# A change to a kernel

A Trainium2 kernel in raw Bass. Each change is traced through the code before it is run; then its result is given, and at the end why.

## The inputs

From the reference program:

~~~python
kernel_name = 'mk_adj_resnorm_d1_adj_r2_e8f7cf'
~~~

The reference program's inputs, by name, type and shape:

~~~text
x: float32 [32, 256, 384]
adj: float32 [32, 256, 256]
L0_gnn_wq: float32 [384, 384]
L0_gnn_bq: float32 [384]
L0_gnn_wk: float32 [384, 384]
L0_gnn_bk: float32 [384]
L0_gnn_wv: float32 [384, 384]
L0_gnn_bv: float32 [384]
L0_gnn_wo: float32 [384, 384]
L0_gnn_bo: float32 [384]
L0_gnn_w1: float32 [384, 1536]
L0_gnn_b1: float32 [1536]
L0_gnn_w2: float32 [1536, 384]
L0_gnn_b2: float32 [384]
L0_gnn_alpha1: float32 [384]
L0_gnn_gamma1: float32 [384]
L0_gnn_alpha2: float32 [384]
L0_gnn_gamma2: float32 [384]
~~~

## The kernel

This version passes the check below. Parts that the changes do not touch are left out, as marked.

~~~python
from contextlib import ExitStack
import concourse.bass as bass
from concourse import mybir
F32 = mybir.dt.float32
F32R = mybir.dt.float32r
ALU = mybir.AluOpType
ACT = mybir.ActivationFunctionType
P = 128
RMS_EPS = 1e-6
LN_EPS = 1e-5
def resnorm_kernel(nc, x, x_t, adj, wq, bq, wk, bk, wv, bv, wo, bo, w1, b1, w2, b2,
                   alpha1, gamma1, alpha2, gamma2, out):
    B, N, D = x.shape
    F = w1.shape[1]
    H = 8
    DH = D // H
    NPAIR = H // 2
    PW = 64 + DH
    KT = D // P
    FT = F // P
    BPB = 2
    TB = BPB * N
    NT = TB // P
    QT = N // P
    NBLK = B // BPB
    STEPS = H * BPB
    LAST = STEPS + 3
    SCALE = float(DH) ** -0.5
    QK0, VP, QKP = 2, NT, 2 * (NPAIR - 1)
    PROJ = QK0 + VP + QKP
# ... lines 31 to 34 left out
    with ExitStack() as ctx:
        cursor = [nc.sbuf_base + (-nc.sbuf_base) % 64]
        def put(name, shape, dt=F32, at=None):
            size = 4
            for n in shape[1:]:
                size *= n
            if at is None:
                at = cursor[0]
                cursor[0] += size + (-size) % 32
            return nc.alloc_sbuf_tensor_at(name, shape, dt, offset=at)
        def sem(name):
            return ctx.enter_context(nc.semaphore(name))
        wq_h, wq_l, wk_h, wk_l = [put(n, [P, KT, NPAIR * PW], F32R) for n in ("wq_h", "wq_l", "wk_h", "wk_l")]
        wv_h, wv_l = put("wv_h", [P, KT, D], F32R), put("wv_l", [P, KT, D], F32R)
        wo_h, wo_l = put("wo_h", [P, NPAIR, D], F32R), put("wo_l", [P, NPAIR, D], F32R)
# ... lines 50 to 53 left out
        ident = put("ident", [P, P])
# ... lines 55 to 62 left out
        nadj = put("nadj", [P, NT, N])
        xt_raw = put("xt_raw", [P, KT, TB])
        xt_h, xt_l = put("xt_h", [P, KT, TB], F32R), put("xt_l", [P, KT, TB], F32R)
        xb = put("xb", [P, NT, D])
        xg = put("xg", [P, 2, D])
        x1 = put("x1", [P, NT, D])
        junk = put("junk", [P, D])
        qh0, ql0, kh0, kl0 = [put(n, [P, TB], F32R) for n in ("qh0", "ql0", "kh0", "kl0")]
        over_ctx = cursor[0]
        ctx_h, ctx_l = put("ctx_h", [P, NPAIR, TB], F32R), put("ctx_l", [P, NPAIR, TB], F32R)
        g_h = put("g_h", [P, 4, TB], F32R, at=over_ctx)
        g_l = put("g_l", [P, 4, TB], F32R, at=over_ctx + 4 * TB * 4)
        over_att = cursor[0]
        qh1, ql1, kh1, kl1 = [put(n, [P, TB], F32R) for n in ("qh1", "ql1", "kh1", "kl1")]
        prob = put("prob", [P, 3, QT * N])
        pt_h, pt_l = put("pt_h", [P, 2, TB], F32R), put("pt_l", [P, 2, TB], F32R)
        row = TB * 4
        x1t_h = put("x1t_h", [P, KT, TB], F32R, at=over_att)
        x1t_l = put("x1t_l", [P, KT, TB], F32R, at=over_att + KT * row)
        tnh = put("tnh", [P, 2, TB], at=over_att + 2 * KT * row)
        sil = put("sil", [P, 2, TB], at=over_att + (2 * KT + 2) * row)
        STAGE = 1536
        stage = [put(f"stage{n}", [P, STAGE], at=over_ctx + n * STAGE * 4) for n in range(6)]
        qh, ql, kh, kl = (qh0, qh1), (ql0, ql1), (kh0, kh1), (kl0, kl1)
        psum = ctx.enter_context(nc.psum_tensor("psum", [P, 8, 512], F32))
        PROJ_BANK, SCORE_BANK, PT_BANK, CTX_BANK = (0, 1), (2, 3), (4, 5), (6, 7)
        WO_BANK = (2, 3, 4, 5)
        X1T_BANK = (6, 7, 2)
        F1_BANK = (2, 3)
        F2_BANK = (4, 5, 6, 7)
        NCHUNK = 10
        w_in = [sem(f"w_in{n}") for n in range(NCHUNK)]
# ... lines 95 to 102 left out
        const_done = sem("const_done")
        ident_done = sem("ident_done")
        scaled = sem("scaled")
        wh_done = sem("wh_done")
        wl_done = sem("wl_done")
        proj_done = sem("proj_done")
        sc_done = sem("sc_done")
        pt_done = sem("pt_done")
        av_done = sem("av_done")
        wo_done = sem("wo_done")
        x1t_done = sem("x1t_done")
# ... lines 114 to 120 left out
        sq1_done = sem("sq1_done")
# ... lines 122 to 127 left out
        max_done = sem("max_done")
        rec_done = sem("rec_done")
        pt_lo = sem("pt_lo")
        ctx_lo = sem("ctx_lo")
        t1_done = sem("t1_done")
        x1_done = sem("x1_done")
        x1t_lo = sem("x1t_lo")
# ... lines 135 to 141 left out
        xt_done = sem("xt_done")
# ... lines 143 to 154 left out
        def since(eng, semaphore, count):
            if not (isinstance(count, int) and count <= 0):
                eng.wait_ge(semaphore, count)
        chunks = [("wq", 0), ("wk", 0), ("wv", 0), ("wo", 0)] + [("w1", k) for k in range(KT)] \
            + [("w2", k) for k in range(FT // 4)]
        assert len(chunks) == NCHUNK
        def stage_of(c):
            return stage[c % len(stage)]
        def chunk_parts(c):
            name, k = chunks[c]
            s = stage_of(c)
            if name in ("wq", "wk"):
                h, l = (wq_h, wq_l) if name == "wq" else (wk_h, wk_l)
                parts = []
                for kk in range(KT):
                    for a in range(2):
                        src = s[:, kk * D:(kk + 1) * D].rearrange("p (r a d) -> p r a d", r=NPAIR, a=2)[:, :, a, :]
                        dst = [w[:, kk, :].rearrange("p (r c) -> p r c", r=NPAIR)[:, :, 64 * a:64 * a + DH]
                               for w in (h, l)]
                        parts.append((src, *dst))
                return parts
            if name == "wv":
                return [(s[:, 0:KT * D].rearrange("p (k n) -> p k n", k=KT), wv_h[:, :, :], wv_l[:, :, :])]
            if name == "wo":
                v = s[:, 0:NPAIR * D].rearrange("p (r n) -> p r n", r=NPAIR)
                return [(v[64 * a:64 * a + DH], wo_h[64 * a:64 * a + DH, :, :], wo_l[64 * a:64 * a + DH, :, :])
                        for a in range(2)]
            if name == "w1":
                return [(s[:, 0:F], w1_h[:, k, :], w1_l[:, k, :])]
            v = s[:, 0:4 * D].rearrange("p (g n) -> p g n", g=4)
            return [(v, w2_h[:, 4 * k:4 * k + 4, :], w2_l[:, 4 * k:4 * k + 4, :])]
        pair_biases = [(bq, nbq), (bk, bkc), (bv, bvc)]
        NCONST = 2 * len(pair_biases) + 2 + 6
        block = ctx.enter_context(nc.Block())
        @block.sync
        def _(sp):
            def load_chunk(c):
                name, k = chunks[c]
                s = stage_of(c)
                if c >= len(stage):
                    sp.wait_ge(wl_done, c - len(stage) + 1)
                if name in ("wq", "wk", "wv"):
                    w = {"wq": wq, "wk": wk, "wv": wv}[name]
                    sp.dma_start(s[:, 0:KT * D].rearrange("p (k n) -> p k n", k=KT),
                                 w.rearrange("(k p) n -> p k n", p=P)).then_inc(w_in[c], 16)
                elif name == "wo":
                    v = s[:, 0:NPAIR * D].rearrange("p (r n) -> p r n", r=NPAIR)
                    src = wo.rearrange("(r a d) n -> a d r n", r=NPAIR, a=2)
                    for a in range(2):
                        sp.dma_start(v[64 * a:64 * a + DH], src[a]).then_inc(w_in[c], 16)
                elif name == "w1":
                    sp.dma_start(s[:, 0:F], w1[k * P:(k + 1) * P, :]).then_inc(w_in[c], 16)
                else:
                    sp.dma_start(s[:, 0:4 * D].rearrange("p (g n) -> p g n", g=4),
                                 w2[4 * k * P:4 * (k + 1) * P, :].rearrange("(g p) n -> p g n", p=P)
                                 ).then_inc(w_in[c], 16)
            def load_xt(i, k):
                sp.dma_start(xt_raw[:, k, :], x_t[k * P:(k + 1) * P, bass.ds(i * TB, TB)]).then_inc(xt_in[k], 16)
            def load_adj(i):
                sp.dma_start(nadj[:, :, :], adj_v[:, bass.ds(i * NT, NT), :]).then_inc(adj_in, 16)
            def load_x(dst, i, t, arrived):
                sp.dma_start(dst, xf[bass.ds(i * TB + t * P, P), :]).then_inc(arrived, 16)
            def loads_and_stores(i, tail, more):
                if tail:
                    j = i - 1
                    for t in range(NT):
                        if t < 2:
                            sp.wait_ge(w_done, j * NT + t + 1)
                            load_x(xg[:, t, :], j, t + 2, xg_in[t])
                    for t in range(NT):
                        sp.wait_ge(out_done, j * NT + t + 1)
                        sp.dma_start(outf[bass.ds(j * TB + t * P, P), :], x1[:, t, :]).then_inc(out_dma[t], 16)
                for t in range(NT):
                    since(sp, t1_done, i * NT - NT + t + 1)
                    load_x(xb[:, t, :], i, t, xb_in[t])
                if more:
                    for k in range(KT):
                        sp.wait_ge(xt_done, i * KT + k + 1)
                        load_xt(i + 1, k)
                    sp.wait_ge(max_done, i * (STEPS * QT) + STEPS * QT)
                    load_adj(i + 1)
                for t in range(2):
                    since(sp, w_done, i * NT - NT + t + 3)
                    load_x(xg[:, t, :], i, t, xg_in[t])
            load_chunk(0)
            load_chunk(1)
            for k in range(KT):
                load_xt(0, k)
            load_chunk(2)
            sp.wait_ge(zero_done, 1)
            for dram, tile in pair_biases:
                src = dram.rearrange("(r a d) -> a d r", r=NPAIR, a=2)
# ... lines 247 to 250 left out
            for tile, dram in ((bo_bc, bo), (gb2_bc, gamma1), (a1_bc, alpha1), (a2_bc, alpha2),
                               (g2_bc, gamma2), (junk, b2)):
                sp.dma_start(tile[:, :], dram.partition_broadcast(P)).then_inc(const_in, 16)
            load_adj(0)
            for c in range(3, NCHUNK):
                load_chunk(c)
            loads_and_stores(0, tail=False, more=True)
            with sp.Fori(1, NBLK - 1) as i:
# ... lines 259 to 270 left out
        def _(pool):
# ... lines 272 to 283 left out
            def normalise(i, s):
                pool.wait_ge(rec_done, i * STEPS + s + 1)
                pool.sem_inc(pool_past, 1)
                for q in range(QT):
                    c = s * QT + q
                    last = pool.tensor_scalar(prob[:, s % 3, q * N:(q + 1) * N], prob[:, s % 3, q * N:(q + 1) * N],
                                              rrec[:, c:c + 1], 0.0, ALU.mult, ALU.add)
                last.then_inc(prob_done, 1)
            def add_xb(i, t):
                pool.wait_ge(xb_in[t], i * 16 + 16)
                pool.tensor_tensor(xb[:, t, :], xb[:, t, :], bo_bc[:, :], ALU.add).then_inc(xb_done, 1)
# ... lines 295 to 303 left out
            def norm1_root(i, t):
                pool.wait_ge(sq1_done, i * NT + t + 1)
                rsqrt_mean(ss1, ms1, r1, t, RMS_EPS, ms1_done, r1_done, i * NT + t + 1)
# ... lines 307 to 321 left out
            def tail_step(j, s):
                if s == 0:
                    norm2_root(j, 0)
                if s == 1:
                    norm2_root(j, 1)
                    norm2_root(j, 2)
                if s == 2:
                    norm2_root(j, 3)
                if s in (4, 5):
                    add_xg(j, s - 2)
                if s in (3, 4, 6, 7):
                    layer_mean(j, {3: 0, 4: 1, 6: 2, 7: 3}[s])
                if s in (4, 5, 7, 8):
                    layer_root(j, {4: 0, 5: 1, 7: 2, 8: 3}[s])
            def work(i, tail, more):
                for s in range(STEPS):
                    if tail:
                        tail_step(i - 1, s)
                    if 9 <= s < 9 + NT and s < 13:
                        add_xb(i, s - 9)
                    if more and s in (13, 14, 15):
                        split_xt(i + 1, s - 13)
                    normalise(i, s)
                for t in range(NT):
                    norm1_root(i, t)
                for t in range(NT):
                    add_b2(i, t)
                if more:
                    negate_adj(i + 1)
                for t in range(2):
                    add_xg(i, t)
# ... lines 353 to 372 left out
                tail_step(NBLK - 1, s)
        @block.scalar
        def _(act):
            def proj_high(n, bank, dst, bias=None):
                act.wait_ge(proj_done, n + 1)
                src = psum[0:dst.shape[0], bank, 0:dst.shape[1]]
                if bias is None:
                    act.activation(dst, src, ACT.Copy).then_inc(proj_h, 1)
                else:
                    act.activation(dst, src, ACT.Identity, bias=bias).then_inc(proj_h, 1)
            def qk_high(i, p, which):
                n = i * PROJ + (which if p == 0 else QK0 + VP + 2 * (p - 1) + which)
                since(act, sc_done, i * STEPS + 4 * (p - 1))
                proj_high(n, PROJ_BANK[which], (qh, kh)[which][p % 2][0:PW, :], (nbq, bkc)[which][0:PW, p:p + 1])
            def v_high(i, t):
                since(act, av_done, i * STEPS)
                proj_high(i * PROJ + QK0 + t, PROJ_BANK[t % 2], v_h[:, t, :])
            def exponentials(i, s):
                for q in range(QT):
                    c = s * QT + q
                    act.wait_ge(max_done, i * (STEPS * QT) + c + 1)
                    part = prob[:, s % 3, q * N:(q + 1) * N]
                    act.activation(part, part, ACT.Exp, bias=nmax[:, c:c + 1], scale=-1.0,
                                   accum_out=rsum[:, c:c + 1]).then_inc(exp_done, 1)
            def pt_high(i, s):
                act.wait_ge(pt_done, i * STEPS + s + 1)
                since(act, av_done, i * STEPS + s - 1)
                act.activation(pt_h[:, s % 2, :], psum[:, PT_BANK[s % 2], :], ACT.Copy).then_inc(pt_hi, 1)
            def ctx_high(i, hd):
                p, a = hd // 2, hd % 2
                m = 64 if a == 0 else DH
                act.wait_ge(av_done, i * STEPS + 2 * hd + 2)
                act.activation(ctx_h[64 * a:64 * a + m, p, :], psum[0:m, CTX_BANK[hd % 2], :], ACT.Identity,
                               bias=bvc[64 * a:64 * a + m, p:p + 1]).then_inc(ctx_hi, 1)
            def square1(i, t):
                act.wait_ge(t1_done, i * NT + t + 1)
                act.activation(psum[:, WO_BANK[t], 0:D], x1[:, t, :], ACT.Square,
                               accum_out=ss1[:, t:t + 1]).then_inc(sq1_done, 1)
            def x1t_high(i, k):
                act.wait_ge(x1t_done, i * KT + k + 1)
                act.activation(x1t_h[:, k, :], psum[:, X1T_BANK[k], :], ACT.Identity,
                               bias=g1c[:, k:k + 1]).then_inc(x1t_hi, 1)
            def silu_terms(i, f):
                act.wait_ge(f1_done, i * FT + f + 1)
                if f >= 2:
                    act.wait_ge(g_lo, i * FT + f - 1)
                src = psum[:, F1_BANK[f % 2], :]
                act.activation(tnh[:, f % 2, :], src, ACT.Tanh, bias=hb1[:, f:f + 1], scale=0.5)
                act.activation(sil[:, f % 2, :], src, ACT.Identity, bias=hb1[:, f:f + 1], scale=0.5)\
                    .then_inc(tz_done, 1)
            def hidden_high(i, f):
                act.wait_ge(g_done, i * FT + f + 1)
                if f >= 4:
                    act.wait_ge(f2_step, i * 8 + f - 3)
                act.activation(g_h[:, f % 4, :], sil[:, f % 2, :], ACT.Copy).then_inc(g_hi, 1)
# ... lines 428 to 436 left out
            def tail_step(j, s):
                if s == 0:
                    for t in range(NT):
                        square2(j, t)
                if s in (4, 5, 7, 8):
                    variance(j, {4: 0, 5: 1, 7: 2, 8: 3}[s])
            def work(i, tail, more):
                for s in range(LAST + 1):
                    if tail:
                        tail_step(i - 1, s)
                    p = s // 4 + 1
                    if p < NPAIR and s % 4 in (2, 3):
                        qk_high(i, p, s % 4 - 2)
                    if more and s in (17, 18):
                        qk_high(i + 1, 0, s - 17)
                    if s % 2 == 1 and 5 <= s <= LAST:
                        ctx_high(i, (s - 5) // 2)
                    if 2 <= s < STEPS + 2:
                        pt_high(i, s - 2)
                    if s < STEPS:
                        exponentials(i, s)
                for t in range(NT):
                    square1(i, t)
                if more:
                    for t in range(NT - 1):
                        v_high(i + 1, t)
                for k in range(KT):
                    x1t_high(i, k)
                if more:
                    v_high(i + 1, NT - 1)
                for f in range(FT):
                    silu_terms(i, f)
                    hidden_high(i, f)
            act.wait_ge(zero_done, 1)
            for c in range(NCHUNK):
                act.wait_ge(w_in[c], 32 if chunks[c][0] == "wo" else 16)
                if c == 0:
                    act.wait_ge(scaled, 1)
                for staged, high, _ in chunk_parts(c):
                    last = act.activation(high, staged, ACT.Copy)
                last.then_inc(wh_done, 1)
                if c == 2:
                    act.wait_ge(const_done, 1)
                    for which in range(2):
                        qk_high(0, 0, which)
                    for t in range(NT):
                        v_high(0, t)
            work(0, tail=False, more=True)
            with act.Fori(1, NBLK - 1) as i:
                work(i, tail=True, more=True)
# ... lines 487 to 490 left out
        def _(dve):
            def low(dst, src, bias, high, done):
                if bias is None:
                    dve.tensor_tensor(dst, src, high.bitcast(F32), ALU.subtract).then_inc(done, 1)
                else:
                    dve.scalar_tensor_tensor(out=dst, in0=src, scalar=bias, in1=high.bitcast(F32),
                                             op0=ALU.add, op1=ALU.subtract).then_inc(done, 1)
            def qk_low(i, p, which):
                n = i * PROJ + (which if p == 0 else QK0 + VP + 2 * (p - 1) + which)
                dve.wait_ge(proj_h, n + 1)
                low((ql, kl)[which][p % 2][0:PW, :], psum[0:PW, PROJ_BANK[which], :],
                    (nbq, bkc)[which][0:PW, p:p + 1], (qh, kh)[which][p % 2][0:PW, :], proj_l)
            def v_low(i, t):
                dve.wait_ge(proj_h, i * PROJ + QK0 + t + 1)
                low(v_l[:, t, :], psum[:, PROJ_BANK[t % 2], 0:D], None, v_h[:, t, :], proj_l)
            def maxima(i, s):
                dve.wait_ge(sc_done, i * STEPS + s + 1)
                since(dve, pt_done, i * STEPS + s - 2)
                if s == 0:
                    dve.wait_ge(nadj_done, i + 1)
                dve.sem_inc(dve_past, 1)
                b = s % BPB
                for q in range(QT):
                    c = s * QT + q
                    dve.tensor_tensor_reduce(prob[:, s % 3, q * N:(q + 1) * N],
                                             psum[:, SCORE_BANK[s % 2], q * N:(q + 1) * N],
                                             nadj[:, b * QT + q, :], 1.0, 3.0e38, ALU.add, ALU.min,
                                             nmax[:, c:c + 1]).then_inc(max_done, 1)
            def reciprocals(i, s):
                dve.wait_ge(exp_done, i * (STEPS * QT) + (s + 1) * QT)
                dve.reciprocal(rrec[:, s * QT:(s + 1) * QT], rsum[:, s * QT:(s + 1) * QT]).then_inc(rec_done, 1)
            def pt_low(i, s):
                dve.wait_ge(pt_hi, i * STEPS + s + 1)
                low(pt_l[:, s % 2, :], psum[:, PT_BANK[s % 2], :], None, pt_h[:, s % 2, :], pt_lo)
            def ctx_low(i, hd):
                p, a = hd // 2, hd % 2
                m = 64 if a == 0 else DH
                dve.wait_ge(ctx_hi, i * H + hd + 1)
                low(ctx_l[64 * a:64 * a + m, p, :], psum[0:m, CTX_BANK[hd % 2], :],
                    bvc[64 * a:64 * a + m, p:p + 1], ctx_h[64 * a:64 * a + m, p, :], ctx_lo)
            def residual1(i, t):
                dve.wait_ge(wo_done, i * NT + t + 1)
                dve.wait_ge(xb_done, i * NT + t + 1)
                since(dve, out_dma[t], i * 16)
                dve.tensor_tensor(x1[:, t, :], psum[:, WO_BANK[t], 0:D], xb[:, t, :], ALU.add).then_inc(t1_done, 1)
            def norm1(i, t):
                dve.wait_ge(r1_done, i * NT + t + 1)
                dve.scalar_tensor_tensor(out=x1[:, t, :], in0=x1[:, t, :], scalar=r1[:, t:t + 1], in1=a1_bc[:, :],
                                         op0=ALU.mult, op1=ALU.mult).then_inc(x1_done, 1)
            def x1t_low(i, k):
                dve.wait_ge(x1t_hi, i * KT + k + 1)
                low(x1t_l[:, k, :], psum[:, X1T_BANK[k], :], g1c[:, k:k + 1], x1t_h[:, k, :], x1t_lo)
            def hidden(i, f):
                dve.wait_ge(tz_done, i * FT + f + 1)
                dve.scalar_tensor_tensor(out=sil[:, f % 2, :], in0=tnh[:, f % 2, :], scalar=1.0, in1=sil[:, f % 2, :],
                                         op0=ALU.add, op1=ALU.mult).then_inc(g_done, 1)
                dve.wait_ge(g_hi, i * FT + f + 1)
                low(g_l[:, f % 4, :], sil[:, f % 2, :], None, g_h[:, f % 4, :], g_lo)
# ... lines 549 to 562 left out
            def tail_step(j, s):
                if s == 0:
                    for t in range(NT):
                        residual2(j, t)
                if s in (2, 3, 5, 6):
                    residual3(j, {2: 0, 3: 1, 5: 2, 6: 3}[s])
                if s in (5, 6, 8, 9):
                    layer_norm(j, {5: 0, 6: 1, 8: 2, 9: 3}[s])
            def work(i, tail, more):
                for s in range(LAST + 1):
                    if tail and s == 0:
                        tail_step(i - 1, s)
                    if s < STEPS:
                        maxima(i, s)
                    p = s // 4 + 1
                    if p < NPAIR and s % 4 in (2, 3):
                        qk_low(i, p, s % 4 - 2)
                    if more and s in (17, 18):
                        qk_low(i + 1, 0, s - 17)
                    if s % 2 == 1 and 5 <= s <= LAST:
                        ctx_low(i, (s - 5) // 2)
                    if 1 <= s <= STEPS:
                        reciprocals(i, s - 1)
                    if 2 <= s < STEPS + 2:
                        pt_low(i, s - 2)
                    if tail and s > 0:
                        tail_step(i - 1, s)
                for t in range(NT):
                    residual1(i, t)
                if more:
                    v_low(i + 1, 0)
                norm1(i, 0)
                norm1(i, 1)
                if more:
                    v_low(i + 1, 1)
                norm1(i, 2)
                norm1(i, 3)
                if more:
                    v_low(i + 1, 2)
                for k in range(KT):
                    x1t_low(i, k)
                if more:
                    v_low(i + 1, NT - 1)
                for f in range(FT):
                    hidden(i, f)
            for w in (nbq, bkc, bvc):
                last = dve.memset(w[:, :], 0.0)
            for w in (wq_h, wq_l, wk_h, wk_l, wo_h, wo_l):
                last = dve.memset(w[:, :, :].bitcast(F32), 0.0)
            last.then_inc(zero_done, 1)
            for c in range(NCHUNK):
                dve.wait_ge(wh_done, c + 1)
                for staged, high, lo in chunk_parts(c):
                    last = dve.tensor_tensor(lo, staged, high.bitcast(F32), ALU.subtract)
                last.then_inc(wl_done, 1)
                if c == 2:
                    for which in range(2):
                        qk_low(0, 0, which)
                    for t in range(NT):
                        v_low(0, t)
            work(0, tail=False, more=True)
            with dve.Fori(1, NBLK - 1) as i:
                work(i, tail=True, more=True)
# ... lines 626 to 629 left out
        def _(pe):
            def three(o, ah, al, bh, bl, start=True, stop=True):
                pe.matmul(o, ah, bh, start=start, stop=False)
                pe.matmul(o, ah, bl, start=False, stop=False)
                return pe.matmul(o, al, bh, start=False, stop=stop)
            def qk_part(i, p, which, k):
                n = i * PROJ + (which if p == 0 else QK0 + VP + 2 * (p - 1) + which)
                if k == 0:
                    since(pe, proj_l, n - 1)
                if p == 0:
                    pe.wait_ge(xt_done, i * KT + k + 1)
                wh, wl = ((wq_h, wq_l), (wk_h, wk_l))[which]
                cols = slice(p * PW, (p + 1) * PW)
                last = three(psum[0:PW, PROJ_BANK[which], :], wh[:, k, cols], wl[:, k, cols],
                             xt_h[:, k, :], xt_l[:, k, :], start=(k == 0), stop=(k == KT - 1))
                if k == KT - 1:
                    last.then_inc(proj_done, 1)
            def v_tile(i, t):
                n = i * PROJ + QK0 + t
                since(pe, proj_l, n - 1)
                tok = slice(t * P, (t + 1) * P)
                for k in range(KT):
                    last = three(psum[:, PROJ_BANK[t % 2], 0:D], xt_h[:, k, tok], xt_l[:, k, tok],
                                 wv_h[:, k, :], wv_l[:, k, :], start=(k == 0), stop=(k == KT - 1))
                last.then_inc(proj_done, 1)
# ... lines 655 to 669 left out
            def transposes(i, s):
                pe.wait_ge(prob_done, i * STEPS + s + 1)
                if s >= 2:
                    pe.wait_ge(pt_lo, i * STEPS + s - 1)
                else:
                    since(pe, sq2_done, i * NT - NT + s + 1)
                for kt in range(QT):
                    for q in range(QT):
                        last = pe.transpose(psum[:, PT_BANK[s % 2], kt * N + q * P:kt * N + (q + 1) * P],
                                            prob[:, s % 3, q * N + kt * P:q * N + (kt + 1) * P], ident[:, :])
                last.then_inc(pt_done, 1)
            def context(i, s):
                hd, b = s // 2, s % 2
                m = 64 if hd % 2 == 0 else DH
                if s == 0:
                    pe.wait_ge(proj_l, i * PROJ + QK0 + VP)
                if b == 0:
                    if hd >= 2:
                        pe.wait_ge(ctx_lo, i * H + hd - 1)
                    else:
                        since(pe, sq2_done, i * NT - NT + 3 + hd)
                pe.wait_ge(pt_lo, i * STEPS + s + 1)
                cols = slice(hd * DH, hd * DH + m)
                for kt in range(QT):
                    ps = slice(kt * N, (kt + 1) * N)
                    last = three(psum[0:m, CTX_BANK[hd % 2], b * N:(b + 1) * N],
                                 v_h[:, b * QT + kt, cols], v_l[:, b * QT + kt, cols],
                                 pt_h[:, s % 2, ps], pt_l[:, s % 2, ps], start=(kt == 0), stop=(kt == QT - 1))
                last.then_inc(av_done, 1)
            def out_proj(i, t, pairs):
                if pairs[0] == 0:
                    if t < 2:
                        pe.wait_ge(max_done, i * (STEPS * QT) + (STEPS - 1 + t) * QT)
                    else:
                        pe.wait_ge(pt_lo, i * STEPS + STEPS - 3 + t)
                if t == 0:
                    pe.wait_ge(ctx_lo, i * H + 2 * (pairs[-1] + 1))
                tok = slice(t * P, (t + 1) * P)
                for p in pairs:
                    last = three(psum[:, WO_BANK[t], 0:D], ctx_h[0:PW, p, tok], ctx_l[0:PW, p, tok],
                                 wo_h[0:PW, p, :], wo_l[0:PW, p, :], start=(p == 0), stop=(p == NPAIR - 1))
                if pairs[-1] == NPAIR - 1:
                    last.then_inc(wo_done, 1)
            def x1_transposes(i):
                pe.wait_ge(x1_done, i * NT + NT)
                pe.wait_ge(ctx_lo, i * H + H)
                pe.wait_ge(sq1_done, i * NT + NT)
                for k in range(KT):
                    for t in range(NT):
                        last = pe.transpose(psum[:, X1T_BANK[k], t * P:(t + 1) * P],
                                            x1[:, t, k * P:(k + 1) * P], ident[:, :])
                    last.then_inc(x1t_done, 1)
            def ff1(i, f):
                if f == 0:
                    pe.wait_ge(x1t_lo, i * KT + KT)
                if f >= 2:
                    pe.wait_ge(tz_done, i * FT + f - 1)
                fs = slice(f * P, (f + 1) * P)
                for k in range(KT):
                    last = three(psum[:, F1_BANK[f % 2], :], w1_h[:, k, fs], w1_l[:, k, fs],
                                 x1t_h[:, k, :], x1t_l[:, k, :], start=(k == 0), stop=(k == KT - 1))
                last.then_inc(f1_done, 1)
            def ff2(i, f):
                pe.wait_ge(g_lo, i * FT + f + 1)
                for t in range(NT):
                    tok = slice(t * P, (t + 1) * P)
                    last = three(psum[:, F2_BANK[t], 0:D], g_h[:, f % 4, tok], g_l[:, f % 4, tok],
                                 w2_h[:, f, :], w2_l[:, f, :], start=(f == 0), stop=(f == FT - 1))
                    if f == FT - 1:
                        last.then_inc(f2_done, 1)
                if f < 8:
                    last.then_inc(f2_step, 1)
            def work(i, more):
                for s in range(STEPS + 3):
                    if s < STEPS:
                        scores(i, s)
                    if 2 <= s < STEPS + 2:
                        transposes(i, s - 2)
                    p = s // 4 + 1
                    if p < NPAIR and s % 4 < 3:
                        for n in (2 * (s % 4), 2 * (s % 4) + 1):
                            qk_part(i, p, n // KT, n % KT)
                    if more and s in (STEPS, STEPS + 1):
                        for k in range(KT):
                            qk_part(i + 1, 0, s - STEPS, k)
                    if s >= 3:
                        context(i, s - 3)
                for t in range(NT):
                    out_proj(i, t, (0, 1, 2))
                for t in range(NT):
                    out_proj(i, t, (3,))
                if more:
                    for t in range(NT - 1):
                        v_tile(i + 1, t)
                x1_transposes(i)
                if more:
                    v_tile(i + 1, NT - 1)
                for f in range(FT + 2):
                    if f < FT:
                        ff1(i, f)
                    if f >= 2:
                        ff2(i, f - 2)
            pe.wait_ge(ident_done, 2)
            pe.wait_ge(wl_done, 2)
            for which in range(2):
                for k in range(KT):
                    qk_part(0, 0, which, k)
            pe.wait_ge(wl_done, 3)
            for t in range(NT):
                v_tile(0, t)
            pe.wait_ge(wl_done, NCHUNK)
            work(0, more=True)
            with pe.Fori(1, NBLK - 1) as i:
                work(i, more=True)
            work(NBLK - 1, more=False)
_INS = ["x", "x_t", "adj"] + ["L0_gnn_" + n for n in (
    "wq", "bq", "wk", "bk", "wv", "bv", "wo", "bo", "w1", "b1", "w2", "b2", "alpha1", "gamma1", "alpha2", "gamma2")]
def kernel(**inputs):
# ... lines 788 to 796 left out
    for name in _INS:
        a = _np.ascontiguousarray(data[name])
        arrays[f"in_{name}_dram"] = a
        args.append(nc.dram_tensor(f"in_{name}_dram", a.shape, _mybir.dt.from_np(a.dtype), kind="ExternalInput").ap())
    out = nc.dram_tensor("out_0_dram", x.shape, _mybir.dt.from_np(x.dtype), kind="ExternalOutput").ap()
# ... lines 802 to 805 left out
~~~

## The check

Each version is built for the chip and then run in the instruction-level simulator with its race detector on. The run must end, and the outputs must be finite and agree with the reference within bounds. A version can fail by a data race, a semaphore race, a deadlock, NaN or inf, wrong values, a read of memory that it has not written, or a refusal by the build. The simulator fills memory that was never written with NaN and refuses most reads of bytes that still belong to an earlier tile.

## Change 1, to the kernel above

~~~diff
--- before.py
+++ after.py
@@ -24,7 +24,9 @@
     QT = N // P
     NBLK = B // BPB
     STEPS = H * BPB
-    LAST = STEPS + 3
+    T_LAG, C_LAG = 3, 4
+    LAST = STEPS + C_LAG
+    SLOTS = T_LAG + 1
     SCALE = float(DH) ** -0.5
     QK0, VP, QKP = 2, NT, 2 * (NPAIR - 1)
     PROJ = QK0 + VP + QKP
@@ -63,9 +65,11 @@
         nadj = put("nadj", [P, NT, N])
         xt_raw = put("xt_raw", [P, KT, TB])
         xt_h, xt_l = put("xt_h", [P, KT, TB], F32R), put("xt_l", [P, KT, TB], F32R)
+        over_xb = cursor[0]
         xb = put("xb", [P, NT, D])
+        over_x1 = cursor[0]
+        x1 = put("x1", [P, NT, D])
         xg = put("xg", [P, 2, D])
-        x1 = put("x1", [P, NT, D])
         junk = put("junk", [P, D])
         qh0, ql0, kh0, kl0 = [put(n, [P, TB], F32R) for n in ("qh0", "ql0", "kh0", "kl0")]
         over_ctx = cursor[0]
@@ -74,21 +78,23 @@
         g_l = put("g_l", [P, 4, TB], F32R, at=over_ctx + 4 * TB * 4)
         over_att = cursor[0]
         qh1, ql1, kh1, kl1 = [put(n, [P, TB], F32R) for n in ("qh1", "ql1", "kh1", "kl1")]
-        prob = put("prob", [P, 3, QT * N])
+        prob = put("prob", [P, SLOTS, QT * N])
         pt_h, pt_l = put("pt_h", [P, 2, TB], F32R), put("pt_l", [P, 2, TB], F32R)
         row = TB * 4
         x1t_h = put("x1t_h", [P, KT, TB], F32R, at=over_att)
         x1t_l = put("x1t_l", [P, KT, TB], F32R, at=over_att + KT * row)
         tnh = put("tnh", [P, 2, TB], at=over_att + 2 * KT * row)
         sil = put("sil", [P, 2, TB], at=over_att + (2 * KT + 2) * row)
-        STAGE = 1536
-        stage = [put(f"stage{n}", [P, STAGE], at=over_ctx + n * STAGE * 4) for n in range(6)]
+        STAGE = NT * D
+        EARLY = 3
+        stage = [put(f"stage{n}", [P, STAGE], at=over_ctx + n * STAGE * 4) for n in range(EARLY)]
+        stage += [put("stage_x1", [P, STAGE], at=over_x1), put("stage_xb", [P, STAGE], at=over_xb)]
         qh, ql, kh, kl = (qh0, qh1), (ql0, ql1), (kh0, kh1), (kl0, kl1)
         psum = ctx.enter_context(nc.psum_tensor("psum", [P, 8, 512], F32))
         PROJ_BANK, SCORE_BANK, PT_BANK, CTX_BANK = (0, 1), (2, 3), (4, 5), (6, 7)
         WO_BANK = (2, 3, 4, 5)
         X1T_BANK = (6, 7, 2)
-        F1_BANK = (2, 3)
+        F1_BANK = (3, 2)
         F2_BANK = (4, 5, 6, 7)
         NCHUNK = 10
         w_in = [sem(f"w_in{n}") for n in range(NCHUNK)]
@@ -159,7 +165,10 @@
             + [("w2", k) for k in range(FT // 4)]
         assert len(chunks) == NCHUNK
         def stage_of(c):
-            return stage[c % len(stage)]
+            return stage[c if c < EARLY else EARLY + (c - EARLY) % 2]
+        def chunk_at(s):
+            c = EARLY + s // 2
+            return c if s % 2 == 1 and c < NCHUNK else None
         def chunk_parts(c):
             name, k = chunks[c]
             s = stage_of(c)
@@ -191,8 +200,8 @@
             def load_chunk(c):
                 name, k = chunks[c]
                 s = stage_of(c)
-                if c >= len(stage):
-                    sp.wait_ge(wl_done, c - len(stage) + 1)
+                if c >= EARLY + 2:
+                    sp.wait_ge(wl_done, c - 1)
                 if name in ("wq", "wk", "wv"):
                     w = {"wq": wq, "wk": wk, "wv": wv}[name]
                     sp.dma_start(s[:, 0:KT * D].rearrange("p (k n) -> p k n", k=KT),
@@ -224,22 +233,25 @@
                     for t in range(NT):
                         sp.wait_ge(out_done, j * NT + t + 1)
                         sp.dma_start(outf[bass.ds(j * TB + t * P, P), :], x1[:, t, :]).then_inc(out_dma[t], 16)
+                if more:
+                    for k in range(KT):
+                        sp.wait_ge(xt_done, i * KT + k + 1)
+                        load_xt(i + 1, k)
+                if not tail:
+                    sp.wait_ge(wl_done, NCHUNK)
                 for t in range(NT):
                     since(sp, t1_done, i * NT - NT + t + 1)
                     load_x(xb[:, t, :], i, t, xb_in[t])
                 if more:
-                    for k in range(KT):
-                        sp.wait_ge(xt_done, i * KT + k + 1)
-                        load_xt(i + 1, k)
                     sp.wait_ge(max_done, i * (STEPS * QT) + STEPS * QT)
                     load_adj(i + 1)
                 for t in range(2):
                     since(sp, w_done, i * NT - NT + t + 3)
                     load_x(xg[:, t, :], i, t, xg_in[t])
             load_chunk(0)
-            load_chunk(1)
             for k in range(KT):
                 load_xt(0, k)
+            load_chunk(1)
             load_chunk(2)
             sp.wait_ge(zero_done, 1)
             for dram, tile in pair_biases:
@@ -252,7 +264,7 @@
                                (g2_bc, gamma2), (junk, b2)):
                 sp.dma_start(tile[:, :], dram.partition_broadcast(P)).then_inc(const_in, 16)
             load_adj(0)
-            for c in range(3, NCHUNK):
+            for c in range(EARLY, NCHUNK):
                 load_chunk(c)
             loads_and_stores(0, tail=False, more=True)
             with sp.Fori(1, NBLK - 1) as i:
@@ -286,7 +298,7 @@
                 pool.sem_inc(pool_past, 1)
                 for q in range(QT):
                     c = s * QT + q
-                    last = pool.tensor_scalar(prob[:, s % 3, q * N:(q + 1) * N], prob[:, s % 3, q * N:(q + 1) * N],
+                    last = pool.tensor_scalar(prob[:, s % SLOTS, q * N:(q + 1) * N], prob[:, s % SLOTS, q * N:(q + 1) * N],
                                               rrec[:, c:c + 1], 0.0, ALU.mult, ALU.add)
                 last.then_inc(prob_done, 1)
             def add_xb(i, t):
@@ -337,11 +349,11 @@
                 for s in range(STEPS):
                     if tail:
                         tail_step(i - 1, s)
-                    if 9 <= s < 9 + NT and s < 13:
-                        add_xb(i, s - 9)
                     if more and s in (13, 14, 15):
                         split_xt(i + 1, s - 13)
                     normalise(i, s)
+                for t in range(NT):
+                    add_xb(i, t)
                 for t in range(NT):
                     norm1_root(i, t)
                 for t in range(NT):
@@ -373,6 +385,13 @@
                 tail_step(NBLK - 1, s)
         @block.scalar
         def _(act):
+            def weights_high(c):
+                act.wait_ge(w_in[c], 32 if chunks[c][0] == "wo" else 16)
+                if c == 0:
+                    act.wait_ge(scaled, 1)
+                for staged, high, _ in chunk_parts(c):
+                    last = act.activation(high, staged, ACT.Copy)
+                last.then_inc(wh_done, 1)
             def proj_high(n, bank, dst, bias=None):
                 act.wait_ge(proj_done, n + 1)
                 src = psum[0:dst.shape[0], bank, 0:dst.shape[1]]
@@ -391,7 +410,7 @@
                 for q in range(QT):
                     c = s * QT + q
                     act.wait_ge(max_done, i * (STEPS * QT) + c + 1)
-                    part = prob[:, s % 3, q * N:(q + 1) * N]
+                    part = prob[:, s % SLOTS, q * N:(q + 1) * N]
                     act.activation(part, part, ACT.Exp, bias=nmax[:, c:c + 1], scale=-1.0,
                                    accum_out=rsum[:, c:c + 1]).then_inc(exp_done, 1)
             def pt_high(i, s):
@@ -449,38 +468,35 @@
                         qk_high(i, p, s % 4 - 2)
                     if more and s in (17, 18):
                         qk_high(i + 1, 0, s - 17)
-                    if s % 2 == 1 and 5 <= s <= LAST:
-                        ctx_high(i, (s - 5) // 2)
-                    if 2 <= s < STEPS + 2:
-                        pt_high(i, s - 2)
+                    if s >= C_LAG + 2 and (s - C_LAG) % 2 == 0:
+                        ctx_high(i, (s - C_LAG - 2) // 2)
+                    if T_LAG <= s < STEPS + T_LAG:
+                        pt_high(i, s - T_LAG)
                     if s < STEPS:
                         exponentials(i, s)
+                    if not tail and chunk_at(s) is not None:
+                        weights_high(chunk_at(s))
+                if more:
+                    for t in range(2):
+                        v_high(i + 1, t)
                 for t in range(NT):
                     square1(i, t)
-                if more:
-                    for t in range(NT - 1):
-                        v_high(i + 1, t)
                 for k in range(KT):
                     x1t_high(i, k)
                 if more:
-                    v_high(i + 1, NT - 1)
+                    for t in range(2, NT):
+                        v_high(i + 1, t)
                 for f in range(FT):
                     silu_terms(i, f)
                     hidden_high(i, f)
             act.wait_ge(zero_done, 1)
-            for c in range(NCHUNK):
-                act.wait_ge(w_in[c], 32 if chunks[c][0] == "wo" else 16)
-                if c == 0:
-                    act.wait_ge(scaled, 1)
-                for staged, high, _ in chunk_parts(c):
-                    last = act.activation(high, staged, ACT.Copy)
-                last.then_inc(wh_done, 1)
-                if c == 2:
-                    act.wait_ge(const_done, 1)
-                    for which in range(2):
-                        qk_high(0, 0, which)
-                    for t in range(NT):
-                        v_high(0, t)
+            for c in range(EARLY):
+                weights_high(c)
+            act.wait_ge(const_done, 1)
+            for which in range(2):
+                qk_high(0, 0, which)
+            for t in range(NT):
+                v_high(0, t)
             work(0, tail=False, more=True)
             with act.Fori(1, NBLK - 1) as i:
                 work(i, tail=True, more=True)
@@ -495,6 +511,11 @@
                 else:
                     dve.scalar_tensor_tensor(out=dst, in0=src, scalar=bias, in1=high.bitcast(F32),
                                              op0=ALU.add, op1=ALU.subtract).then_inc(done, 1)
+            def weights_low(c):
+                dve.wait_ge(wh_done, c + 1)
+                for staged, high, lo in chunk_parts(c):
+                    last = dve.tensor_tensor(lo, staged, high.bitcast(F32), ALU.subtract)
+                last.then_inc(wl_done, 1)
             def qk_low(i, p, which):
                 n = i * PROJ + (which if p == 0 else QK0 + VP + 2 * (p - 1) + which)
                 dve.wait_ge(proj_h, n + 1)
@@ -505,14 +526,14 @@
                 low(v_l[:, t, :], psum[:, PROJ_BANK[t % 2], 0:D], None, v_h[:, t, :], proj_l)
             def maxima(i, s):
                 dve.wait_ge(sc_done, i * STEPS + s + 1)
-                since(dve, pt_done, i * STEPS + s - 2)
+                since(dve, pt_done, i * STEPS + s - SLOTS + 1)
                 if s == 0:
                     dve.wait_ge(nadj_done, i + 1)
                 dve.sem_inc(dve_past, 1)
                 b = s % BPB
                 for q in range(QT):
                     c = s * QT + q
-                    dve.tensor_tensor_reduce(prob[:, s % 3, q * N:(q + 1) * N],
+                    dve.tensor_tensor_reduce(prob[:, s % SLOTS, q * N:(q + 1) * N],
                                              psum[:, SCORE_BANK[s % 2], q * N:(q + 1) * N],
                                              nadj[:, b * QT + q, :], 1.0, 3.0e38, ALU.add, ALU.min,
                                              nmax[:, c:c + 1]).then_inc(max_done, 1)
@@ -579,47 +600,45 @@
                         qk_low(i, p, s % 4 - 2)
                     if more and s in (17, 18):
                         qk_low(i + 1, 0, s - 17)
-                    if s % 2 == 1 and 5 <= s <= LAST:
-                        ctx_low(i, (s - 5) // 2)
+                    if s >= C_LAG + 2 and (s - C_LAG) % 2 == 0:
+                        ctx_low(i, (s - C_LAG - 2) // 2)
                     if 1 <= s <= STEPS:
                         reciprocals(i, s - 1)
-                    if 2 <= s < STEPS + 2:
-                        pt_low(i, s - 2)
+                    if T_LAG <= s < STEPS + T_LAG:
+                        pt_low(i, s - T_LAG)
                     if tail and s > 0:
                         tail_step(i - 1, s)
+                    if not tail and chunk_at(s) is not None:
+                        weights_low(chunk_at(s))
+                if more:
+                    for t in range(2):
+                        v_low(i + 1, t)
                 for t in range(NT):
                     residual1(i, t)
-                if more:
-                    v_low(i + 1, 0)
-                norm1(i, 0)
-                norm1(i, 1)
-                if more:
-                    v_low(i + 1, 1)
-                norm1(i, 2)
-                norm1(i, 3)
-                if more:
-                    v_low(i + 1, 2)
+                    if t > 0:
+                        norm1(i, t - 1)
+                norm1(i, NT - 1)
                 for k in range(KT):
                     x1t_low(i, k)
                 if more:
-                    v_low(i + 1, NT - 1)
+                    for t in range(2, NT):
+                        v_low(i + 1, t)
                 for f in range(FT):
                     hidden(i, f)
             for w in (nbq, bkc, bvc):
                 last = dve.memset(w[:, :], 0.0)
-            for w in (wq_h, wq_l, wk_h, wk_l, wo_h, wo_l):
-                last = dve.memset(w[:, :, :].bitcast(F32), 0.0)
+            for w in (wq_h, wq_l, wk_h, wk_l):
+                gaps = w[:, :, :].rearrange("p k (r c) -> p (k r) c", r=NPAIR)[:, :, DH:64]
+                last = dve.memset(gaps.bitcast(F32), 0.0)
+            for w in (wo_h, wo_l):
+                last = dve.memset(w[32:64, :, :].bitcast(F32), 0.0)
             last.then_inc(zero_done, 1)
-            for c in range(NCHUNK):
-                dve.wait_ge(wh_done, c + 1)
-                for staged, high, lo in chunk_parts(c):
-                    last = dve.tensor_tensor(lo, staged, high.bitcast(F32), ALU.subtract)
-                last.then_inc(wl_done, 1)
-                if c == 2:
-                    for which in range(2):
-                        qk_low(0, 0, which)
-                    for t in range(NT):
-                        v_low(0, t)
+            for c in range(EARLY):
+                weights_low(c)
+            for which in range(2):
+                qk_low(0, 0, which)
+            for t in range(NT):
+                v_low(0, t)
             work(0, tail=False, more=True)
             with dve.Fori(1, NBLK - 1) as i:
                 work(i, tail=True, more=True)
@@ -676,7 +695,7 @@
                 for kt in range(QT):
                     for q in range(QT):
                         last = pe.transpose(psum[:, PT_BANK[s % 2], kt * N + q * P:kt * N + (q + 1) * P],
-                                            prob[:, s % 3, q * N + kt * P:q * N + (kt + 1) * P], ident[:, :])
+                                            prob[:, s % SLOTS, q * N + kt * P:q * N + (kt + 1) * P], ident[:, :])
                 last.then_inc(pt_done, 1)
             def context(i, s):
                 hd, b = s // 2, s % 2
@@ -696,41 +715,45 @@
                                  v_h[:, b * QT + kt, cols], v_l[:, b * QT + kt, cols],
                                  pt_h[:, s % 2, ps], pt_l[:, s % 2, ps], start=(kt == 0), stop=(kt == QT - 1))
                 last.then_inc(av_done, 1)
-            def out_proj(i, t, pairs):
-                if pairs[0] == 0:
-                    if t < 2:
-                        pe.wait_ge(max_done, i * (STEPS * QT) + (STEPS - 1 + t) * QT)
-                    else:
-                        pe.wait_ge(pt_lo, i * STEPS + STEPS - 3 + t)
-                if t == 0:
-                    pe.wait_ge(ctx_lo, i * H + 2 * (pairs[-1] + 1))
+            def out_proj(i, t):
+                if t < 2:
+                    pe.wait_ge(max_done, i * (STEPS * QT) + (STEPS - 1 + t) * QT)
+                else:
+                    pe.wait_ge(pt_lo, i * STEPS + STEPS - 3 + t)
                 tok = slice(t * P, (t + 1) * P)
-                for p in pairs:
+                for p in range(NPAIR):
+                    if t == 0:
+                        pe.wait_ge(ctx_lo, i * H + 2 * (p + 1))
+                        pe.wait_ge(wl_done, EARLY + 1)
                     last = three(psum[:, WO_BANK[t], 0:D], ctx_h[0:PW, p, tok], ctx_l[0:PW, p, tok],
                                  wo_h[0:PW, p, :], wo_l[0:PW, p, :], start=(p == 0), stop=(p == NPAIR - 1))
-                if pairs[-1] == NPAIR - 1:
-                    last.then_inc(wo_done, 1)
-            def x1_transposes(i):
-                pe.wait_ge(x1_done, i * NT + NT)
-                pe.wait_ge(ctx_lo, i * H + H)
-                pe.wait_ge(sq1_done, i * NT + NT)
+                last.then_inc(wo_done, 1)
+            def x1_transposes(i, t):
+                pe.wait_ge(x1_done, i * NT + t + 1)
+                if t == 0:
+                    pe.wait_ge(sq1_done, i * NT + 1)
                 for k in range(KT):
-                    for t in range(NT):
-                        last = pe.transpose(psum[:, X1T_BANK[k], t * P:(t + 1) * P],
-                                            x1[:, t, k * P:(k + 1) * P], ident[:, :])
-                    last.then_inc(x1t_done, 1)
+                    last = pe.transpose(psum[:, X1T_BANK[k], t * P:(t + 1) * P],
+                                        x1[:, t, k * P:(k + 1) * P], ident[:, :])
+                    if t == NT - 1:
+                        last.then_inc(x1t_done, 1)
             def ff1(i, f):
                 if f == 0:
-                    pe.wait_ge(x1t_lo, i * KT + KT)
+                    pe.wait_ge(sq1_done, i * NT + 2)
                 if f >= 2:
                     pe.wait_ge(tz_done, i * FT + f - 1)
                 fs = slice(f * P, (f + 1) * P)
                 for k in range(KT):
+                    if f == 0:
+                        pe.wait_ge(x1t_lo, i * KT + k + 1)
+                        pe.wait_ge(wl_done, EARLY + 2 + k)
                     last = three(psum[:, F1_BANK[f % 2], :], w1_h[:, k, fs], w1_l[:, k, fs],
                                  x1t_h[:, k, :], x1t_l[:, k, :], start=(k == 0), stop=(k == KT - 1))
                 last.then_inc(f1_done, 1)
             def ff2(i, f):
                 pe.wait_ge(g_lo, i * FT + f + 1)
+                if f % 4 == 0:
+                    pe.wait_ge(wl_done, EARLY + 1 + KT + f // 4 + 1)
                 for t in range(NT):
                     tok = slice(t * P, (t + 1) * P)
                     last = three(psum[:, F2_BANK[t], 0:D], g_h[:, f % 4, tok], g_l[:, f % 4, tok],
@@ -740,11 +763,11 @@
                 if f < 8:
                     last.then_inc(f2_step, 1)
             def work(i, more):
-                for s in range(STEPS + 3):
+                for s in range(STEPS + C_LAG):
                     if s < STEPS:
                         scores(i, s)
-                    if 2 <= s < STEPS + 2:
-                        transposes(i, s - 2)
+                    if T_LAG <= s < STEPS + T_LAG:
+                        transposes(i, s - T_LAG)
                     p = s // 4 + 1
                     if p < NPAIR and s % 4 < 3:
                         for n in (2 * (s % 4), 2 * (s % 4) + 1):
@@ -752,18 +775,19 @@
                     if more and s in (STEPS, STEPS + 1):
                         for k in range(KT):
                             qk_part(i + 1, 0, s - STEPS, k)
-                    if s >= 3:
-                        context(i, s - 3)
+                    if s >= C_LAG:
+                        context(i, s - C_LAG)
+                    if more and s in (STEPS + 2, STEPS + 3):
+                        v_tile(i + 1, s - STEPS - 2)
                 for t in range(NT):
-                    out_proj(i, t, (0, 1, 2))
-                for t in range(NT):
-                    out_proj(i, t, (3,))
+                    out_proj(i, t)
+                x1_transposes(i, 0)
                 if more:
-                    for t in range(NT - 1):
-                        v_tile(i + 1, t)
-                x1_transposes(i)
+                    v_tile(i + 1, 2)
+                for t in range(1, NT):
+                    x1_transposes(i, t)
                 if more:
-                    v_tile(i + 1, NT - 1)
+                    v_tile(i + 1, 3)
                 for f in range(FT + 2):
                     if f < FT:
                         ff1(i, f)
@@ -777,7 +801,6 @@
             pe.wait_ge(wl_done, 3)
             for t in range(NT):
                 v_tile(0, t)
-            pe.wait_ge(wl_done, NCHUNK)
             work(0, more=True)
             with pe.Fori(1, NBLK - 1) as i:
                 work(i, more=True)
~~~

### Trace

1. Hunks in order. Constants: `T_LAG=3`, `C_LAG=4`, `LAST=20`, `SLOTS=4`. Layout: `x1` before `xg`, `prob` gets 4 slots, stages go from 6 to 3 plus `stage_x1` and `stage_xb`, `F1_BANK=(3,2)`. `stage_of` changed, `chunk_at` new. SP: chunk waits, `load_xt` ahead of `xb`, `wl_done` wait. Pool: `add_xb` after all `normalise`. ACT and DVE: chunks 3..9 move into block 0, `v_high`/`v_low` and `norm1` reordered, narrower memsets. PE: new lags, split `x1_transposes`, one-pass `out_proj`, waits on `sq1_done`, `x1t_lo`, `wl_done` distributed.

2. Shapes. Bank width 512 gives TB=512; BPB=2 gives N=256, QT=2, NT=4. `X1T_BANK` of three gives KT=3, D=384, DH=48, PW=112. NCHUNK=10=4+3+FT/4 gives FT=12, F=1536. STEPS=16, PROJ=12. STAGE=NT*D=1536 equals the old constant.

3. Early stages. They cover over_ctx bytes 0..18432; ctx takes 16384, so stage2 reaches the first 2048 bytes of the attention area, `qh1`. `qh1` is first written by `qk_high(0,1,0)` after `proj_done`, from a PE that passed `pe.wait_ge(wl_done, 3)`. ctx is written later still. Clean.

4. Stages on live tiles. Do chunks collide with `x1` or `xb`? Chunks 3,5,7,9 use `x1`; 4,6,8 use `xb`; each is 6144 bytes, the size of the tile. Chunk 5 waits `wl_done>=4`, so chunk 3 was read by DVE, which had waited `wh_done` from ACT; chunk 9 waits 8, chunk 7 finished. SP loads `xb` only after `sp.wait_ge(wl_done, NCHUNK)`. `x1` is first written by `residual1(0,0)`, whose `xb_done` wait leads through Pool's `xb_in` wait back to SP's wait for `wl_done` 10, so it is ordered after `weights_low(9)` (s=13), whose `wh_done` wait covers ACT and the DMA.

5. Can that stall? `chunk_at`: s=1→3, 7→6, 13→9, 15→None. At s=1 ACT does `exponentials` then chunk 3; DVE has already issued `maxima(1)`, so no cycle. SP's `load_chunk(9)` needs DVE s=9. Then `load_xt(1,k)` precedes the wait for 10, so Pool's split at s=13 is fed; its own waits are unseen. `add_xb` follows all 16 normalisations and waits on `xb_in`, which needs only DVE s=13. In a tail block SP reaches the loads after `out_done`, from DVE s=9. No cycle.

6. Zero gaps. Query and key columns written are 0:48 and 64:112 per pair; the memset takes 48:64 for every (k r), strides 448 and 112, mergeable as 4*112=448. `wo` rows written are 0:48 and 64:112; `w[32:64]` covers 48..63, and rows 32..47 are rewritten after `zero_done`. PE reads only 0:112. Every byte read has a writer.

7. Four slots. Reuse at step s needs step s-4's transposes: `i*STEPS + s - 3`, which is count (s-4)+1. For s=4 that is 1; for s=15 it is 12. PE issues transposes s-4 in its step s-1, before scores s, so no deadlock. All four users say `s % SLOTS`.

8. Lags. ACT/DVE `pt` runs s=3..18, ctx at even s=6..20 for heads 0..7. Head 7 needs `context(15)`, PE s=19. `context(14)` at s=18 waits for head 5's `ctx_lo`, DVE s=16. `pt_high(s)` at step s+3 needs `context(s-2)`, PE step s+2. All satisfiable.

9. Aliases. From over_att: `x1t_h` 0..6144, `x1t_l` to 12288, `tnh` to 16384, `sil` to 20480; now q/k odd 0..8192, `prob` to 16384, `pt_h` to 20480. Forward: x1t is written after `x1t_done`, and PE issued every transpose and context of the block before that. The Trainium skill states that matmuls start and complete in program order. Backward: `scores(i+1,0)` follows `ff2(11)`, which waited for `g_lo` 12, so x1t, `tnh` and `sil` are spent before `maxima` or `pt_high` writes.

10. Early v tiles. `v_tile(i+1,0)` has n=2, bank 0, waits `proj_l` base+1 (DVE s=17); tile 1 waits base+2 (s=18); tiles 2 and 3 wait base+3 and +4, the lows of tiles 0 and 1 issued before `residual1`. `v_high(i+1)` waits for `av_done` of all 16 contexts. ACT, DVE and PE number the tiles alike.

11. Removed bank waits. Banks 6 and 7: the `ctx_lo` H wait went from `x1_transposes`, but `out_proj` t=0, p=3 waits for H earlier on PE. Bank 2: `sq1_done` 1 implies residual and square of t=0 are finished. Bank 3 for f=0 waits for `sq1_done` 2. f=1 in bank 2 comes after f=0 waited for all three `x1t_lo`. Banks 4 and 5: ff2(0) needs `g_lo`, hence `tz_done`, issued by ACT after all four squares; ACT's queue is strict FIFO.

12. Swapped `F1_BANK` against the next block: bank 2 now ends with f=11 instead of f=10. `scores` is unseen and may wait for the old order. Yet PE has passed `g_lo` 12, which implies `tz_done` 12, so both banks have been read.

13. Norm order. DVE: residuals 0, 1, norm 0, residual 2, norm 1, residual 3, norms 2, 3. Pool adds all `xb` first, then roots in order; ACT squares follow `t1_done`. `norm1(0)` needs only `sq1_done` 1. `x1t_done` rises per k at t=3, so a count of 3 still means all transposes. The bodies of `rsqrt_mean` and `add_b2` are unseen.

14. Weight waits replacing 10: `out_proj` 4 (wo is chunk 3), `ff1` 5+k (w1), `ff2` 8+f//4 (8, 9, 10 for w2). Exact.

15. Space. Growth is one slot, 2048 bytes. Known and inferred tiles: q/k weights 21504, wv 9216, wo 12288, w1 and w2 36864 each, v 12288, ident 512, broadcasts 7680, nadj 4096, xt 18432, xb 6144, x1 6144, xg 3072, junk 1536, qh0 group 8192, ctx 16384, attention 24576: 225792, against 229376. Small tiles and `sbuf_base` are unseen, so the total cannot be closed; the earlier 223744 already built, and roughly 1 KiB of small tiles would fit.

16. Weighing. No broken order, count or unwritten byte appears. The riskiest new access is staging weights in `x1` and `xb`, closed by `sp.wait_ge(wl_done, NCHUNK)` ahead of the `xb` loads and by `residual1` waiting for `xb_done`, which follows those loads. What remains is the tight SBUF sum and the unseen helpers. The forecast is that the version passes.

Verdict before the run: it passes the check (chance of passing: 85 in 100).

### Result

The version passed the check.

## Why change 1 passed

A near version deadlocked:

~~~text
DeadlockException: Deadlock detected!
simulate(): machine quiescent with 7 timeline(s) still parked — deadlock:
  Core 0: ACT waits for PE, PE waits for PL, PL waits for SP, SP waits for DVE, DVE waits for ACT.
  The program has branches, so an instruction said to be still to come may never run.
  Core 0: ACT is stuck at I-1154 (EventSemaphore, just before kernel.py:418): pt_done (Sem135) is 9 and must be >= 10. PE I-3495 (Matmult, kernel.py:696) would add 1, but comes 4 instructions after I-3491, where PE is stuck; 38 more instructions would add to it.
[cut]
~~~

From that version to this one:

~~~diff
--- before.py
+++ after.py
@@ -234,4 +234,8 @@
                         sp.wait_ge(out_done, j * NT + t + 1)
                         sp.dma_start(outf[bass.ds(j * TB + t * P, P), :], x1[:, t, :]).then_inc(out_dma[t], 16)
+                if more:
+                    for k in range(KT):
+                        sp.wait_ge(xt_done, i * KT + k + 1)
+                        load_xt(i + 1, k)
                 if not tail:
                     sp.wait_ge(wl_done, NCHUNK)
@@ -240,7 +244,4 @@
                     load_x(xb[:, t, :], i, t, xb_in[t])
                 if more:
-                    for k in range(KT):
-                        sp.wait_ge(xt_done, i * KT + k + 1)
-                        load_xt(i + 1, k)
                     sp.wait_ge(max_done, i * (STEPS * QT) + STEPS * QT)
                     load_adj(i + 1)
@@ -349,9 +350,9 @@
                     if tail:
                         tail_step(i - 1, s)
-                    if 9 <= s < 9 + NT and s < 13:
-                        add_xb(i, s - 9)
                     if more and s in (13, 14, 15):
                         split_xt(i + 1, s - 13)
                     normalise(i, s)
+                for t in range(NT):
+                    add_xb(i, t)
                 for t in range(NT):
                     norm1_root(i, t)
~~~

It could most easily have broken in block 0. The dead `xb` tile now stages weights, so SP holds its loads behind `sp.wait_ge(wl_done, NCHUNK)`. The tenth count comes from `weights_low(9)` on DVE at s=13.

The near version had Pool run `add_xb(i, s - 9)` before `normalise(i, s)` at s=9. `add_xb(0, 0)` waits for `xb_in[0]`, so `normalise(0, 9)` never came and `prob_done` stayed at 9. PE then held at `transposes(0, 9)`.

The message shows ACT needing `pt_done` 10, which is `pt_high(0, 9)` at s=12, with the missing increment 4 instructions past the blocked PE wait. Four is the QT*QT transposes. DVE waits for ACT, likely in `pt_low(0, 9)` at s=12, one step short of `weights_low(9)`. That closes the printed ring ACT, PE, PL, SP, DVE.

In this version `add_xb` follows all sixteen `normalise` calls. DVE at s=13 needs only `pt_hi` 11, hence `normalise` through 10, so the loads are released.

In the original kernel the s=9 placement was safe: there the chunk loads queued ahead of the `xb` loads on SP waited for `wl_done` 4 at most, and ACT and DVE split all ten chunks before `work`.

The deciding rule comes from the code's waits and is confirmed by the message: an engine's wait must not depend on work queued behind it.

On a chip. No chip run of this version is shown, and a pass in the simulator leaves that open.

The trace in hindsight. The forecast was right. Step 5 decided it: "`add_xb` follows all 16 normalisations", with `xb_in` needing only DVE s=13. It did not spell out that DVE s=13 needs Pool only through `normalise` 10.



Steps 5, 12, 13 and 15 rest partly on left-out lines: the waits of Pool's split, where `out_done` rises, `scores`, `rsqrt_mean`, `add_b2` and the small tiles. "roughly 1 KiB" in step 15 was a guess; the printed sum of 225792 recounts correctly. The pass settles, for the build and simulator only, the space doubt and the swapped `F1_BANK`.

To carry over. When a load is delayed behind a late semaphore count because its tile is reused for staging, follow each consumer of that load and check that no work queued behind its wait is needed to reach the count.
